# A change to a kernel

A Trainium2 kernel in raw Bass. Each change is traced through the code before it is run; then its result is given, and at the end why.

## The inputs

From the reference program:

~~~python
kernel_name = 'mk_adaln_d1_jaxref_r4_8ba7d6'
~~~

The reference program's inputs, by name, type and shape:

~~~text
L0_attn_x: float32 [1, 4096, 256]
L0_attn_Wq: float32 [256, 256]
L0_attn_Wk: float32 [256, 256]
L0_attn_Wv: float32 [256, 256]
L0_attn_Wo: float32 [256, 256]
L0_ffn_ln_scale: float32 [256]
L0_ffn_ln_bias: float32 [256]
L0_ffn_attn_w: float32 [256, 256]
L0_ffn_attn_b: float32 [256]
L0_ffn_gate_w: float32 [8, 256]
L0_ffn_w1: float32 [8, 256, 1024]
L0_ffn_b1: float32 [8, 1024]
L0_ffn_w2: float32 [8, 1024, 256]
L0_ffn_b2: float32 [8, 256]
L0_ffn_next_w: float32 [256, 256]
L0_ffn_next_b: float32 [256]
L0_c: float32 [1, 256]
L0_wmod: float32 [256, 1536]
~~~

## The kernel

This version passes the check below. Parts that the changes do not touch are left out, as marked.

~~~python
from contextlib import ExitStack
import numpy as np
import concourse.bass as bass
from concourse import mybir
from concourse.alu_op_type import AluOpType as ALU
F32 = mybir.dt.float32
BF16 = mybir.dt.bfloat16
F32R = mybir.dt.float32r
ACT = mybir.ActivationFunctionType
AX_X = mybir.AxisListType.X
P = 128
S = 4096
D = 256
# ... lines 14 to 17 left out
CW = 512
CHUNKS = S // CW
TILES = CW // P
HALF = D // P
# ... lines 22 to 36 left out
VW = HD + 1
# ... lines 38 to 43 left out
FREE = 1
# ... lines 45 to 55 left out
QRING = 6
# ... lines 57 to 133 left out
        after = read_by(banks) if banks else None
# ... lines 135 to 212 left out
def build(nc, x, wqk, wvT, woT, lnsb, attnT, attnb, w1, b1, w2, b2, nextT, nextb, cvec, wmod,
          rope, ident, halves, later, ownrows, out):
    parts = nc.dram_tensor("parts_scratch", [PARTS, 2, HD // 2, 2 * JH, QUADS, S], F32, kind="Internal").ap()
    with ExitStack() as whole:
        def sem(name):
            return whole.enter_context(nc.semaphore(name))
# ... lines 219 to 224 left out
        mod_bc = keep("mod_bc", [P, 6 * D])
# ... lines 226 to 228 left out
        project(nc, sem, bank, whole, dict(
            x=x, wqk=wqk, wvT=wvT, woT=woT, cvec=cvec, wmod=wmod, rope=rope, ident=ident, parts=parts,
            id_f=id_f, mod_bc=mod_bc, mod_col=mod_col, wo_g=wo_g, att_o=att_o, halves=halves, later=later,
            ownrows=ownrows))
        feed(nc, sem, bank, dict(
            x=x, lnsb=lnsb, attnT=attnT, attnb=attnb, w1=w1, b1=b1, w2=w2, b2=b2, nextT=nextT, nextb=nextb,
            id_f=id_f, mod_bc=mod_bc, mod_col=mod_col, wo_g=wo_g, att_o=att_o, out=out))
def begin(engine, *semaphores):
    for s in semaphores:
        engine.sem_inc(s, FREE)
def alone(engine, passed):
    engine.sem_inc(passed, 1)
def project(nc, sem, bank, whole, a):
    with ExitStack() as ctx:
        v_all = ctx.enter_context(nc.sbuf_tensor("v_all", [P, QUADS, S // P, JH, VW], F32))
# ... lines 244 to 247 left out
def project_block(nc, sem, bank, ctx, a, v_all):
# ... lines 249 to 265 left out
    mv = sb("mv", [P, 2, TILES, 2])
    var_e = sb("var_e", [P, 2, TILES])
    rstd = sb("rstd", [P, 2, TILES])
    xn = sb("xn", [P, TILES, D])
# ... lines 270 to 282 left out
    st_done, mv_done, var_done, rstd_done, xn_done = (sem("st_done"), sem("mv_done"), sem("var_done"),
                                                      sem("rstd_done"), sem("xn_done"))
# ... lines 285 to 291 left out
    T_BANKS, V_BANKS, QK_BANKS = (0, 1), (2, 3), 4
# ... lines 293 to 299 left out
    with nc.Block() as block:
        @block.sync
        def _(sp):
            begin(sp, *stored)
            def load_x(i, off):
                if off >= 2:
                    sp.wait_ge(xn_done, TILES * (i * 2 + off - 1))
# ... lines 307 to 317 left out
            def store(i, off, n):
                done = (p1_done, p2_done)[n]
                sp.wait_ge(done, (FREE if n == 1 else 0) + 2 * (i * 2 + off) + 2)
# ... lines 321 to 350 left out
            for n in range(PARTS):
                sp.wait_ge(stored[n], FREE + 16 * STORES * CHUNKS)
        @block.gpsimd
        def _(pool):
# ... lines 355 to 357 left out
            def inverse_std(i, off):
                pool.wait_ge(mv_done, TILES * (i * 2 + off + 1))
                if off >= 2:
                    pool.wait_ge(xn_done, TILES * (i * 2 + off - 1))
                alone(pool, passed_pool)
                nc.gpsimd.tensor_scalar(var_e[:, off % 2, :], mv[:, off % 2, :, 1], EPS, None, ALU.add)\
                    .then_inc(var_done, 1)
                pool.wait_ge(var_done, i * 2 + off + 1)
                nc.gpsimd.tensor_tensor(rstd[:, off % 2, :], var_e[:, off % 2, :], half_neg[:, :], ALU.pow)\
                    .then_inc(rstd_done, 1)
            def by_sin(i, off):
                par = off % 2
                pool.wait_ge(cs_in[par], 16 * (i + off // 2 + 1))
                if off:
                    pool.wait_ge(rot_done, 2 * (i * 2 + off - 1))
                for eo in range(2):
                    pool.wait_ge(qk_ev, 2 * (i * 2 + off) + eo + 1)
                    nc.gpsimd.tensor_tensor(rest[:, par, eo, :, :], qk[:, eo, :, :],
                                            cs[:, par, 1:2, :].broadcast_to([P, 2, CW]), ALU.mult)\
# ... lines 377 to 387 left out
        def _(dve):
            begin(dve, p2_done)
            def moments(i, off):
                par = off % 2
                dve.wait_ge(x_in[par], 16 * (i + off // 2 + 1))
                for t in range(TILES):
                    nc.vector.bn_stats(stats[:, par, t, :], xs[:, par, t, :]).then_inc(st_done, 1)
                for t in range(TILES):
                    dve.wait_ge(st_done, TILES * (i * 2 + off) + t + 1)
                    alone(dve, passed_dve)
                    nc.vector.bn_aggr(mv[:, par, t, :], stats[:, par, t, :]).then_inc(mv_done, 1)
            def normalise(i, off):
                par = off % 2
                dve.wait_ge(rstd_done, i * 2 + off + 1)
                if off:
                    dve.wait_ge(hT_ps, HALF * (i * 2 + off))
                for t in range(TILES):
                    nc.vector.tensor_scalar(xn[:, t, :], xs[:, par, t, :], mv[:, par, t, 0:1],
                                            rstd[:, par, t:t + 1], ALU.subtract, ALU.mult).then_inc(xn_done, 1)
            def by_cos(i, off):
                par = off % 2
                dve.wait_ge(cs_in[par], 16 * (i + off // 2 + 1))
                if off:
                    dve.wait_ge(p2_done, FREE + 2 * (i * 2 + off - 1))
                for eo in range(2):
                    dve.wait_ge(qk_ev, 2 * (i * 2 + off) + eo + 1)
                    nc.vector.tensor_tensor(rot[:, par, eo, :, :], qk[:, eo, :, :],
                                            cs[:, par, 0:1, :].broadcast_to([P, 2, CW]), ALU.mult)\
                        .then_inc(cos_done, 1)
            def rotate(i, off):
                par = off % 2
                dve.wait_ge(sin_done, 2 * (i * 2 + off) + 2)
                dve.wait_ge(cos_done, 2 * (i * 2 + off) + 2)
                for eo in range(2):
                    nc.vector.tensor_tensor(rot[:, par, eo, :, :], rot[:, par, eo, :, :], rest[:, par, 1 - eo, :, :],
                                            ALU.subtract if eo == 0 else ALU.add).then_inc(rot_done, 1)
            def cut(i, off):
                par = off % 2
                dve.wait_ge(rot_done, 2 * (i * 2 + off) + 2)
                dve.wait_ge(stored[1], FREE + 16 * STORES * (i * 2 + off))
                for eo in range(2):
                    dve.wait_ge(p1_done, 2 * (i * 2 + off) + eo + 1)
                    nc.vector.tensor_tensor(pp[1][:, eo, :, :], rot[:, par, eo, :, :], pp[0][:, eo, :, :].bitcast(F32),
                                            ALU.subtract).then_inc(p2_done, 1)
            def modulation():
                dve.wait_ge(mod_ps, 3)
                for n in (1, 2):
                    nc.vector.tensor_copy(a["mod_bc"][:, n * 512:(n + 1) * 512], bank(n - 1)).then_inc(mod_ev, 1)
                for k, plus in ((2, 0.0), (3, 1.0)):
                    nc.vector.tensor_scalar(a["mod_col"][:, 2 * k:2 * k + 2], bank(QK_BANKS)[:, 2 * k:2 * k + 2], plus,
                                            None, ALU.add).then_inc(mod_ev, 1)
                dve.wait_ge(mod_ev, 6)
                nc.vector.tensor_scalar(a["mod_bc"][:, 4 * D:5 * D], a["mod_bc"][:, 4 * D:5 * D], 1.0, None, ALU.add)\
                    .then_inc(mod_ev, 1)
                for n, k in enumerate((2, 5)):
                    gate = a["mod_bc"][:, k * D:(k + 1) * D]
                    nc.vector.tensor_scalar(gate_s[:, n, :], gate, 0.0, 2.0, ALU.is_ge, ALU.mult).then_inc(gate_st, 1)
                    nc.vector.scalar_tensor_tensor(out=gate_m[:, n, :], in0=gate, scalar=-1.0, in1=gate,
                                                   op0=ALU.mult, op1=ALU.max).then_inc(gate_st, 1)
# ... lines 447 to 450 left out
                for n, k in enumerate((2, 5)):
                    nc.vector.scalar_tensor_tensor(out=a["mod_bc"][:, k * D:(k + 1) * D], in0=gate_s[:, n, :],
                                                   scalar=-1.0, in1=gate_m[:, n, :], op0=ALU.add, op1=ALU.mult)\
                        .then_inc(gate_st, 1)
                dve.wait_ge(gate_st, 8)
                for h in range(HALF):
                    nc.vector.tensor_tensor(a["wo_g"][:, h, :], w_o[:, h, :], a["mod_bc"][:, 2 * D:3 * D], ALU.mult)\
# ... lines 458 to 460 left out
            nc.vector.tensor_scalar(c_inv[:, :], c_exp[:, :], 1.0, None, ALU.add).then_inc(silu_s, 1)
# ... lines 462 to 464 left out
            nc.vector.tensor_tensor(c_silu[:, :], c_col[:, :], c_exp[:, :], ALU.mult).then_inc(silu_s, 1)
            moments(0, 0)
            normalise(0, 0)
            dve.wait_ge(mod_ps, 1)
            for k, plus in ((0, 0.0), (1, 1.0)):
                nc.vector.tensor_scalar(a["mod_col"][:, 2 * k:2 * k + 2], bank(QK_BANKS)[:, 2 * k:2 * k + 2], plus,
                                        None, ALU.add).then_inc(mod_ev, 1)
            dve.wait_ge(silu_s, 3)
            dve.wait_ge(ones_set, 1)
            for h in range(HALF):
                nc.vector.tensor_scalar(c_wide[:, h, :], ones[:, :], c_silu[:, h:h + 1], None, ALU.mult)\
                    .then_inc(silu_s, 1)
            def slot(i, off):
                if off:
                    rotate(i, off - 1)
                if off + 1 < CHUNKS:
                    normalise(i, off + 1)
# ... lines 482 to 492 left out
        def _(act):
# ... lines 494 to 520 left out
            def part1(i, off):
                act.wait_ge(stored[0], FREE + 16 * STORES * (i * 2 + off))
                act.wait_ge(p2_done, FREE + 2 * (i * 2 + off))
# ... lines 524 to 538 left out
        def _(pe):
            def mod_columns(chunks):
                for k, m in chunks:
                    for half in range(HALF):
                        for h in range(HALF):
                            col = m * D + half * P
                            mm = nc.tensor.matmul(bank(QK_BANKS)[:, 2 * k + half:2 * k + half + 1],
                                                  w_m[:, h, col:col + P], c_silu[:, h:h + 1],
                                                  start=(h == 0), stop=(h == HALF - 1))
                mm.then_inc(mod_ps, 1)
            def turn(i, off):
                pe.wait_ge(xn_done, TILES * (i * 2 + off + 1))
                if off:
                    pe.wait_ge(hT_ev, HALF * (i * 2 + off))
                for h in range(HALF):
                    for t in range(TILES):
                        mm = nc.tensor.transpose(bank(T_BANKS[h])[:, t * P:(t + 1) * P], xn[:, t, h * P:(h + 1) * P],
                                                 a["id_f"][:, :])
                    mm.then_inc(hT_ps, 1)
            def slot(i, off):
# ... lines 559 to 561 left out
                for eo in range(2):
                    if off:
                        pe.wait_ge(qk_ev, 2 * (i * 2 + off - 1) + eo + 1)
                    for b in range(2):
                        for h in range(HALF):
                            mm = nc.tensor.matmul(bank(QK_BANKS + 2 * eo + b), w_qk[:, h, eo, b, :],
                                                  hT[:, off % 2, h, :], start=(h == 0), stop=(h == HALF - 1))
                    mm.then_inc(qk_ps, 1)
# ... lines 570 to 575 left out
                for t in range(TILES):
                    for h in range(HALF):
                        mm = nc.tensor.matmul(bank(V_BANKS[t // 2])[:, (t % 2) * D:(t % 2 + 1) * D],
                                              hT[:, off % 2, h, t * P:(t + 1) * P], w_v[:, h, :],
                                              start=(h == 0), stop=(h == HALF - 1))
                    mm.then_inc(v_ps, 1)
# ... lines 582 to 592 left out
            for n in (1, 2):
                for h in range(HALF):
                    mm = nc.tensor.matmul(bank(n - 1), c_wide[:, h, :], w_m[:, h, n * 512:(n + 1) * 512],
                                          start=(h == 0), stop=(h == HALF - 1))
            mm.then_inc(mod_ps, 1)
            pe.wait_ge(qk_ev, 2 * CHUNKS)
            mod_columns(((2, 3), (3, 4)))
def attend_block(nc, sem, bank, ctx, a, v_all):
# ... lines 601 to 627 left out
    with nc.Block() as block:
        @block.sync
        def _(sp):
# ... lines 631 to 646 left out
            def spread(n):
                sp.wait_ge(act_read, ACT_AT["turn", n, None])
                for r in range(RTILES):
                    rows = slice(r * RT + KROWS, r * RT + ROWS)
                    for t in range(TILES):
                        first = (t * RTILES + r) * MCOLS
                        sp.dma_start(q_aug[rows, n % QRING, :, t * P:(t + 1) * P].bitcast(F32),
                                     m_rows[first:first + MCOLS, n % 2, :].unsqueeze(1)
                                     .broadcast_to([MCOLS, JP, P])).then_inc(rows_in[n % QRING], 16)
# ... lines 656 to 661 left out
            for r in range(RTILES):
                rows = slice(r * RT + KROWS, r * RT + ROWS)
                for b in range(JP):
                    sp.dma_start(k_aug[rows, b, :, :].bitcast(F32), prob[0:MCOLS, 0, b:b + 1, :]
                                 .broadcast_to([MCOLS, KRING, CW])).then_inc(ones_put, 16)
# ... lines 667 to 682 left out
        def _(pe):
# ... lines 684 to 689 left out
            def scores(s, b, banks, after):
# ... lines 691 to 697 left out
                for r in range(RTILES):
                    rows = slice(r * RT, r * RT + ROWS)
                    mm = nc.tensor.matmul(bank(banks[r])[:, q0:CW], keys[rows], q_aug[rows, n % QRING, b, q0:CW],
                                          start=True, stop=True)
                    if t < 0:
                        mm.then_inc(score_done, 1)
                if t >= 0:
                    for half in range(RTILES):
                        for r in range(RTILES):
                            tile = slice(r * RT, (r + 1) * RT)
                            mm = nc.tensor.matmul(bank(banks[r])[:, q0:q0 + P], id_h[tile, half, :],
                                                  later_h[tile, half, :], start=False, stop=True, skip_group_check=True)
                            if half:
                                mm.then_inc(score_done, 1)
            def most(i, banks, after):
# ... lines 713 to 720 left out
                for r in range(RTILES):
                    rows = slice(r * RT, r * RT + KROWS)
                    mm = nc.tensor.matmul(bank(banks[r])[:, 0:width], q_aug[rows, n % QRING, b, t * P:(t + 1) * P],
                                          k_aug[rows, b, key_slot(n, kc)[0], 0:width], start=True, stop=True)
                    if not unit_diag(i):
                        mm.then_inc(most_done, 1)
                if unit_diag(i):
                    for half in range(RTILES):
                        for r in range(RTILES):
                            tile = slice(r * RT, (r + 1) * RT)
                            mm = nc.tensor.matmul(bank(banks[r])[:, t * P:width], later_h[tile, half, :],
                                                  id_h[tile, half, :], start=False, stop=True, skip_group_check=True)
                            if half:
                                mm.then_inc(most_done, 1)
# ... lines 735 to 739 left out
            def norm(n, banks, after):
                pe.wait_ge(act_read, ACT_AT["out", n, None])
                banks_read(after)
                for t in range(TILES):
                    mm = nc.tensor.transpose(bank(banks[0])[:, t * P:(t + 1) * P], o_sb[:, n % 2, t * P:(t + 1) * P],
                                             a["id_f"][:, :])
                mm.then_inc(norm_done, 1)
            def values(s):
# ... lines 748 to 753 left out
                for j in range(JH):
                    mm = nc.tensor.matmul(pv[32 * j:32 * j + VW, q0:CW], v_all[:, g, kb, j, :],
                                          prob[:, s % PROBS, j, q0:CW], start=(kb == 0), stop=(s == LAST[n]),
                                          skip_group_check=True)
                mm.then_inc(pv_done, 1)
# ... lines 759 to 803 left out
        def _(dve):
# ... lines 805 to 808 left out
                                        ALU.max).then_inc(dve_read, 1)
            def negate(n):
                c = TASKS[n][1]
                dve.wait_ge(dve_read, DVE_AT["most", LAST_UNIT[n], RTILES - 1])
                nc.vector.tensor_reduce(nm[:, n % QRING, :, :, :].rearrange("p r b t -> p (r b t)"),
                                        mx[:, n % QRING, :, :, :, 0:c + 1].rearrange("p r b t k -> p (r b t) k"),
                                        AX_X, ALU.max, negate=True).then_inc(nm_done, 1)
            def norm(n, from_bank):
                g, c = TASKS[n]
                dve.wait_ge(norm_done, n + 1)
                blocks = bank(from_bank).rearrange("p (t j v) -> p t j v", t=TILES, j=JH)
                nc.vector.reciprocal(l_inv[:, n % 2, :, :, :], blocks[:, :, :, HD:HD + 1]).then_inc(linv_done, 1)
                dve.wait_ge(linv_done, n + 1)
                nc.vector.tensor_tensor(
                    a["att_o"][:, c * TILES:(c + 1) * TILES, g * JH * HD:(g + 1) * JH * HD]
                    .rearrange("p t (j d) -> p t j d", j=JH),
                    blocks[:, :, :, 0:HD], l_inv[:, n % 2, :, :, :].broadcast_to([P, TILES, JH, HD]),
                    ALU.mult).then_inc(dve_read, 1)
            nc.vector.memset(pv, 0.0).then_inc(pv_zero, 1)
            for item in DVE_ORDER:
                if item[0] == "most":
                    most(*item[1:])
                elif item[0] == "nm":
                    negate(item[1])
                else:
                    norm(item[1], item[3])
        @block.gpsimd
        def _(pool):
            nc.gpsimd.memset(nm_p[:, :, :].bitcast(F32), 0.0).then_inc(pad_set, 1)
            pool.wait_ge(pad_set, 1)
            pool.wait_ge(masks_in, 32)
            nc.gpsimd.tensor_copy(id_h[:, :, :].rearrange("p h c -> p (h c)"), o_sb[:, 0, 0:RTILES * P])\
                .then_inc(masks_cut, 1)
            nc.gpsimd.tensor_copy(later_h[:, :, :].rearrange("p h c -> p (h c)"), o_sb[:, 1, 0:RTILES * P])\
                .then_inc(masks_cut, 1)
            def cut(n):
                hi, lo = [nm_p[:, n % QRING, 0:NMROWS]
                          .rearrange("p (t r n b) -> p n r b t", r=RTILES, n=PARTS, b=JP)[:, m] for m in range(PARTS)]
                pool.wait_ge(nm_done, n + 1)
                nc.gpsimd.tensor_copy(hi, nm[:, n % QRING, :, :, :]).then_inc(cut_done, 1)
                pool.wait_ge(cut_done, 2 * n + 1)
                nc.gpsimd.tensor_tensor(lo, nm[:, n % QRING, :, :, :], hi.bitcast(F32), ALU.subtract).then_inc(cut_done, 1)
            for n in range(len(TASKS)):
                cut(n)
def feed(nc, sem, bank, a):
    with ExitStack() as ctx:
        x1 = ctx.enter_context(nc.sbuf_tensor("x1", [P, S // P, D], F32))
        xaT = a["att_o"][:, :, :].rearrange("p (c h t) d -> p c h (t d)", c=CHUNKS, h=HALF)
        def weights(name, shape, dt=F32):
            return ctx.enter_context(nc.sbuf_tensor(name, shape, dt))
        e = dict(w1_s=weights("w1_s", [P, HALF, HID]), w2_s=weights("w2_s", [P, HK, D]),
                 w1_p=[weights(f"w1_{part}", [P, HALF, HID], F32R) for part in ("hi", "lo")],
                 w2_p=[weights(f"w2_{part}", [P, HK, D], F32R) for part in ("hi", "lo")])
        for name in ("w1_in", "w2_in", "w1_hi", "w1_lo", "w2_hi", "w2_lo"):
            e[name] = sem(f"{name}_done")
        with ExitStack() as mine:
            mix_block(nc, sem, bank, mine, a, x1, xaT, e)
        with ExitStack() as mine:
            expert_block(nc, sem, bank, mine, a, x1, xaT, e)
def mix_block(nc, sem, bank, ctx, a, x1, xaT, e):
    def sb(name, shape, dt=F32):
        return ctx.enter_context(nc.sbuf_tensor(name, shape, dt))
    w_a = sb("w_a", [P, HALF, D])
    ab_col = sb("ab_col", [P, HALF])
    ln_col = sb("ln_col", [P, 2 * HALF])
    half_neg = sb("half_neg2", [P, TILES])
    xs = sb("xs2", [P, 2, TILES, D])
    oc = sb("oc", [P, 2, TILES, D])
    oT = sb("oT", [P, 2, HALF, CW])
    stats = sb("stats2", [P, 2, 2, TILES, 6])
    mv = sb("mv2", [P, 2, 2, TILES, 2])
    var_e = sb("var_e2", [P, 2, 2, TILES])
    rstd = sb("rstd2", [P, 2, 2, TILES])
    xn = sb("xn2", [P, 2, 2, TILES, D])
    h2 = sb("h2", [P, 2, TILES, D])
    h2T = sb("h2T", [P, 2, HALF, CW])
    x3T = sb("x3T", [P, HALF, CW])
    passed_dve, passed_pool, passed_sp = sem("m_passed_dve"), sem("m_passed_pool"), sem("m_passed_sp")
    w_in, x_in, o_in = sem("m_w_in"), [sem("m_x_in0"), sem("m_x_in1")], [sem("m_o_in0"), sem("m_o_in1")]
    half_set = sem("m_half_set")
# ... lines 889 to 895 stand in the diff
    SLOTS = CHUNKS + 2
    def there(i, off):
        return not isinstance(i, int) or 0 <= off < CHUNKS
    def slots(engine, slot):
        for s in range(2):
            slot(0, s)
        with engine.Fori(0, 2) as i:
            for off in (2, 3):
                slot(i, off)
        for s in range(6, SLOTS):
            slot(0, s)
    with nc.Block() as block:
        @block.sync
        def _(sp):
            def load_o(i, off):
                if off >= 2:
                    sp.wait_ge(oT_ps, HALF * (i * 2 + off - 1))
                    alone(sp, passed_sp)
                sp.dma_start(oc[:, off % 2, :, :], a["att_o"][:, bass.ds((i * 2 + off) * TILES, TILES), :])\
                    .then_inc(o_in[off % 2], 16)
            def load_x(i, off):
                if off >= 2:
                    sp.wait_ge(x1_done, FREE + 2 * (i * 2 + off - 1))
                    alone(sp, passed_sp)
                sp.dma_start(xs[:, off % 2, :, :],
                             a["x"][0, bass.ds((i * 2 + off) * CW, CW), :].rearrange("(t p) d -> p t d", p=P))\
                    .then_inc(x_in[off % 2], 16)
            load_o(0, 0)
            load_x(0, 0)
            load_o(0, 1)
            load_x(0, 1)
            sp.dma_start(e["w1_s"][:, :, :], a["w1"][0].rearrange("(h p) n -> p h n", p=P)).then_inc(e["w1_in"], 16)
            sp.dma_start(e["w2_s"][:, :, :], a["w2"][0].rearrange("(k p) n -> p k n", p=P)).then_inc(e["w2_in"], 16)
            sp.dma_start(w_a[:, :, :], a["attnT"].rearrange("(h p) n -> p h n", p=P)).then_inc(w_in, 16)
            sp.dma_start(ab_col[:, :], a["attnb"]).then_inc(w_in, 16)
            sp.dma_start(ln_col[:, :], a["lnsb"]).then_inc(w_in, 16)
            with sp.Fori(0, CHUNKS // 2 - 1) as i:
                for off in (2, 3):
                    load_o(i, off)
                    load_x(i, off)
            for par in range(2):
                sp.wait_ge(o_in[par], 16 * CHUNKS // 2)
                sp.wait_ge(x_in[par], 16 * CHUNKS // 2)
        @block.tensor
        def _(pe):
            begin(pe, at_ps, x3_ps)
            def turn(i, off, banks, at, done):
                for h in range(HALF):
                    for t in range(TILES):
                        mm = nc.tensor.transpose(bank(banks[h])[:, t * P:(t + 1) * P], at[:, t, h * P:(h + 1) * P],
                                                 a["id_f"][:, :])
                    mm.then_inc(done, 1)
            def turn_o(i, off):
                pe.wait_ge(o_in[off % 2], 16 * (i + off // 2 + 1))
                if off:
                    pe.wait_ge(oT_ev, HALF * (i * 2 + off))
                if off >= 3:
                    pe.wait_ge(xa_done, FREE + HALF * (i * 2 + off - 3))
                turn(i, off, O_BANKS, oc[:, off % 2], oT_ps)
            def slot(i, off):
                if there(i, off):
                    pe.wait_ge(oT_ev, HALF * (i * 2 + off + 1))
                    pe.wait_ge(x1_done, FREE + 2 * (i * 2 + off))
                    for t in range(TILES):
                        for h in range(HALF):
                            mm = nc.tensor.matmul(bank(WO_BANKS[t // 2])[:, (t % 2) * D:(t % 2 + 1) * D],
                                                  oT[:, off % 2, h, t * P:(t + 1) * P], a["wo_g"][:, h, :],
                                                  start=(h == 0), stop=(h == HALF - 1))
                        if t % 2:
                            mm.then_inc(wo_ps, 1)
                back = (i, off - 2)
                if there(*back):
                    pe.wait_ge(xn_done[1], FREE + TILES * (i * 2 + off - 1))
                    pe.wait_ge(x3T_ev, FREE + HALF * (i * 2 + off - 2))
                    turn(*back, X3_BANKS, xn[:, 1, off % 2], x3_ps)
                if there(i, off + 1):
                    turn_o(i, off + 1)
                if there(i, off - 1):
                    pe.wait_ge(h2_done, i * 2 + off)
                    if off >= 2:
                        pe.wait_ge(h2T_ev, HALF * (i * 2 + off - 1))
                    turn(i, off - 1, H_BANKS, h2[:, (off - 1) % 2], h2_ps)
                if there(*back):
                    pe.wait_ge(w_in, 48)
                    pe.wait_ge(x3T_ev, FREE + HALF * (i * 2 + off - 1))
                    if there(i, off + 1):
                        pe.wait_ge(oT_ev, HALF * (i * 2 + off + 2))
                    for m in range(HALF):
                        if not there(i, off + 1):
                            pe.wait_ge(xa_done, FREE + HALF * (off - 3) + m + 1)
                        for h in range(HALF):
                            mm = nc.tensor.matmul(bank(O_BANKS[m]), w_a[:, h, m * P:(m + 1) * P],
                                                  x3T[:, h, :], start=(h == 0), stop=(h == HALF - 1))
                        mm.then_inc(at_ps, 1)
            turn_o(0, 0)
            slots(pe, slot)
        @block.scalar
        def _(act):
            begin(act, x3T_ev)
            def take_o(i, off):
                if off >= 2:
                    act.wait_ge(wo_ps, 2 * (i * 2 + off - 1))
                for h in range(HALF):
                    act.wait_ge(oT_ps, HALF * (i * 2 + off) + h + 1)
                    nc.scalar.activation(oT[:, off % 2, h, :], bank(O_BANKS[h]), ACT.Copy).then_inc(oT_ev, 1)
            def slot(i, off):
                if there(i, off - 2):
                    act.wait_ge(at_ps, FREE + HALF * (i * 2 + off - 2))
                    for h in range(HALF):
                        act.wait_ge(x3_ps, FREE + HALF * (i * 2 + off - 2) + h + 1)
                        nc.scalar.activation(x3T[:, h, :], bank(X3_BANKS[h]), ACT.Identity,
                                             bias=ln_col[:, HALF + h:HALF + h + 1], scale=ln_col[:, h:h + 1])\
                            .then_inc(x3T_ev, 1)
                if there(i, off + 1):
                    take_o(i, off + 1)
                if there(i, off - 1):
                    if off >= 2:
                        act.wait_ge(xa_done, FREE + HALF * (i * 2 + off - 2))
                    for h in range(HALF):
                        act.wait_ge(h2_ps, HALF * (i * 2 + off - 1) + h + 1)
                        nc.scalar.activation(h2T[:, (off - 1) % 2, h, :], bank(H_BANKS[h]), ACT.Copy)\
                            .then_inc(h2T_ev, 1)
                if off == SLOTS - 4:
                    act.wait_ge(e["w1_in"], 16)
                    for h in range(HALF):
                        nc.scalar.activation(e["w1_p"][0][:, h, :], e["w1_s"][:, h, :], ACT.Copy).then_inc(e["w1_hi"], 1)
                if off == SLOTS - 3:
                    act.wait_ge(e["w2_in"], 16)
                    for ks in K_HALVES:
                        nc.scalar.activation(e["w2_p"][0][:, ks, :], e["w2_s"][:, ks, :], ACT.Copy)\
                            .then_inc(e["w2_hi"], 1)
            take_o(0, 0)
            act.wait_ge(w_in, 48)
            slots(act, slot)
        @block.vector
        def _(dve):
            begin(dve, x1_done, xa_done, xn_done[1])
            dve.wait_ge(w_in, 48)
            def moments(k, i, off, src):
                par = off % 2
                for t in range(TILES):
                    nc.vector.bn_stats(stats[:, k, par, t, :], src(t)).then_inc(st_done[k], 1)
                for t in range(TILES):
                    dve.wait_ge(st_done[k], TILES * (i * 2 + off) + t + 1)
                    alone(dve, passed_dve)
                    nc.vector.bn_aggr(mv[:, k, par, t, :], stats[:, k, par, t, :]).then_inc(mv_done[k], 1)
            def normalise(k, i, off, src):
                par = off % 2
                dve.wait_ge(rstd_done[k], i * 2 + off + 1)
# ... lines 1045 to 1050 stand in the diff
                    dve.wait_ge(x_in[par], 16 * (i + off // 2 + 1))
                    for b in range(2):
                        dve.wait_ge(wo_ps, 2 * (i * 2 + off) + b + 1)
                        nc.vector.tensor_tensor(
                            x1[:, bass.ds((i * 2 + off) * TILES + 2 * b, 2), :],
                            bank(WO_BANKS[b]).rearrange("p (t d) -> p t d", t=2),
                            xs[:, par, 2 * b:2 * b + 2, :], ALU.add).then_inc(x1_done, 1)
                    dve.wait_ge(x1_done, FREE + 2 * (i * 2 + off) + 2)
                    alone(dve, passed_dve)
                    tile = lambda t: x1[:, bass.ds((i * 2 + off) * TILES + t, 1), :].rearrange("p o d -> p (o d)")
                    moments(0, i, off, tile)
                if there(i, off - 1):
# ... lines 1063 to 1071 stand in the diff
                    normalise(1, i, off - 1, lambda t: h2[:, last, t, :])
                if there(i, off - 2):
                    dve.wait_ge(h2T_ev, HALF * (i * 2 + off - 1))
                    for m in range(HALF):
                        dve.wait_ge(at_ps, FREE + HALF * (i * 2 + off - 2) + m + 1)
                        nc.vector.scalar_tensor_tensor(
                            out=xaT[:, bass.ds(i * 2 + off - 2, 1), m, :].rearrange("p o s -> p (o s)"), in0=bank(O_BANKS[m]),
                            scalar=ab_col[:, m:m + 1], in1=h2T[:, par, m, :], op0=ALU.add, op1=ALU.add)\
                            .then_inc(xa_done, 1)
            slots(dve, slot)
        @block.gpsimd
        def _(pool):
            nc.gpsimd.memset(half_neg[:, :], -0.5).then_inc(half_set, 1)
            pool.wait_ge(half_set, 1)
# ... lines 1086 to 1093 stand in the diff
                pool.wait_ge(var_done[k], i * 2 + off + 1)
                nc.gpsimd.tensor_tensor(rstd[:, k, par, :], var_e[:, k, par, :], half_neg[:, :], ALU.pow)\
                    .then_inc(rstd_done[k], 1)
            def slot(i, off):
                par = off % 2
                if there(i, off):
# ... lines 1100 to 1117 stand in the diff
                nc.gpsimd.tensor_tensor(e["w1_p"][1][:, h, :], e["w1_s"][:, h, :], e["w1_p"][0][:, h, :].bitcast(F32),
                                        ALU.subtract).then_inc(e["w1_lo"], 1)
            for n, ks in enumerate(K_HALVES):
                pool.wait_ge(e["w2_hi"], n + 1)
                nc.gpsimd.tensor_tensor(e["w2_p"][1][:, ks, :], e["w2_s"][:, ks, :], e["w2_p"][0][:, ks, :].bitcast(F32),
                                        ALU.subtract).then_inc(e["w2_lo"], 1)
def expert_block(nc, sem, bank, ctx, a, x1, xaT, early):
    def sb(name, shape, dt=F32):
        return ctx.enter_context(nc.sbuf_tensor(name, shape, dt))
    HB = 4
    MB = 2
    TE = CW // MB
    w1_s, w1_p, w2_s, w2_p = early["w1_s"], early["w1_p"], early["w2_s"], early["w2_p"]
    b1_s = sb("b1_s", [P, 2, HK])
    b2_s = sb("b2_s", [P, 2, HALF])
    w_n = sb("w_n", [P, HALF, D])
    w_n_p = [sb(f"w_n_{part}", [P, HALF, D], F32R) for part in ("hi", "lo")]
    nb_bc = sb("nb_bc", [P, D])
    xe_p = [sb(f"xe_{part}", [P, HALF, MB, TE], F32R) for part in ("hi", "lo")]
    hid = sb("hid", [P, HB, CW])
    hid_p = [sb(f"hid_{part}", [P, HK, CW], F32R) for part in ("hi", "lo")]
    eoT = sb("eoT", [P, HALF, CW])
    eo_p = [sb(f"eo_{part}", [P, HALF, CW], F32R) for part in ("hi", "lo")]
    y = sb("y", [P, 2, 2, D])
    yg = sb("yg", [P, 2, 2, D])
    w_in, w_cut = sem("e_w_in"), sem("e_w_cut")
    passed_sp, passed_pool, passed_dve = sem("e_passed_sp"), sem("e_passed_pool"), sem("e_passed_dve")
    w1_in, w2_in, w1_hi, w1_lo, w2_hi, w2_lo = (early["w1_in"], early["w2_in"], early["w1_hi"], early["w1_lo"],
                                                early["w2_hi"], early["w2_lo"])
    b1_in, b2_in = [sem("b1_in0"), sem("b1_in1")], [sem("b2_in0"), sem("b2_in1")]
    x_hi, x_lo = sem("x_hi_done"), sem("x_lo_done")
    h_ps, h_act, h_hi, h_lo = sem("h_ps"), sem("h_act"), sem("h_hi_done"), sem("h_lo_done")
    e_ps, e_ev, e_hi, e_lo = sem("e_ps"), sem("e_ev"), sem("e_hi_done"), sem("e_lo_done")
    n_ps, y_pre, y_act, y_gate, y_done = sem("n_ps"), sem("y_pre"), sem("y_act"), sem("y_gate"), sem("y_done")
    y_out = [sem("y_out0"), sem("y_out1")]
    PASSES = ((0, 0), (0, 1), (1, 0))
    def product(out, lhs, rhs, start, stop):
        for n, (p, q) in enumerate(PASSES):
            mm = nc.tensor.matmul(out, lhs(p), rhs(q), start=start and n == 0, stop=stop and n == len(PASSES) - 1)
        return mm
    def slots(engine, slot):
        slot(0, 0)
        with engine.Fori(0, EXPERTS // 2 - 1) as i:
            for off in (1, 2):
                slot(i, off)
        for e in (EXPERTS - 1, EXPERTS):
            slot(0, e)
    with nc.Block() as block:
        @block.sync
        def _(sp):
            begin(sp, y_pre, y_done, *y_out)
            def load_1(i, off):
                if off:
                    sp.wait_ge(w1_lo, 2 * (i * 2 + off))
                    alone(sp, passed_sp)
                    sp.dma_start(w1_s[:, :, :],
                                 a["w1"][bass.ds(i * 2 + off, 1), :, :].rearrange("o (h p) n -> p (o h) n", p=P))\
                        .then_inc(w1_in, 16)
                if off >= 2:
                    sp.wait_ge(h_act, HK * (i * 2 + off - 1))
                    alone(sp, passed_sp)
                sp.dma_start(b1_s[:, off % 2, :], a["b1"][bass.ds(i * 2 + off, 1), :, :].rearrange("o p k -> p (o k)"))\
                    .then_inc(b1_in[off % 2], 16)
            def load_2(i, off):
                if off:
                    sp.wait_ge(w2_lo, 2 * (i * 2 + off))
                    alone(sp, passed_sp)
                    sp.dma_start(w2_s[:, :, :],
                                 a["w2"][bass.ds(i * 2 + off, 1), :, :].rearrange("o (k p) n -> p (o k) n", p=P))\
                        .then_inc(w2_in, 16)
                if off >= 2:
                    sp.wait_ge(e_ev, HALF * (i * 2 + off - 1))
                    alone(sp, passed_sp)
                sp.dma_start(b2_s[:, off % 2, :], a["b2"][bass.ds(i * 2 + off, 1), :, :].rearrange("o p k -> p (o k)"))\
                    .then_inc(b2_in[off % 2], 16)
            def slot(i, off):
                if off < EXPERTS - 1:
                    load_1(i, off + 1)
                    load_2(i, off + 1)
                if off:
                    e = i * 2 + off - 1
                    for b in range(MB):
                        sp.wait_ge(y_done, FREE + 2 * e + b + 1)
# ... lines 1201 to 1206 left out
            sp.dma_start(nb_bc[:, :], a["nextb"].rearrange("(a n) -> a n", a=1).broadcast_to([P, D])).then_inc(w_in, 16)
            slots(sp, slot)
            for b in range(MB):
                sp.wait_ge(y_out[b], FREE + 16 * EXPERTS)
        @block.tensor
        def _(pe):
            def slot(i, off):
                e = i * 2 + off
                if off < EXPERTS:
                    pe.wait_ge(w1_lo, 2 * (e + 1))
                    pe.wait_ge(x_lo, e + 1)
                    for k in range(HK):
                        if off or k >= HB:
                            pe.wait_ge(h_act, e * HK + k - HB + 1)
                        for h in range(HALF):
                            mm = product(bank(k % HB), lambda p: w1_p[p][:, h, k * P:(k + 1) * P],
                                         lambda q: xe_p[q][:, h, :, :].rearrange("p m s -> p (m s)"),
                                         h == 0, h == HALF - 1)
                        mm.then_inc(h_ps, 1)
                if off:
# ... lines 1227 to 1229 left out
                    pe.wait_ge(y_pre, FREE + 2 * (e - 1))
                    for b in range(MB):
                        for t in range(2):
                            tok = (2 * b + t) * P
                            for h in range(HALF):
                                mm = product(bank(6 + b)[:, t * D:(t + 1) * D], lambda p: eo_p[p][:, h, tok:tok + P],
                                             lambda q: w_n_p[q][:, h, :], h == 0, h == HALF - 1)
                        mm.then_inc(n_ps, 1)
                if off < EXPERTS:
# ... lines 1239 to 1241 left out
                    for m in range(HALF):
                        for k in range(HK):
                            if m == 0:
                                pe.wait_ge(h_lo, e * HK + k + 1)
                            mm = product(bank(4 + m), lambda p: w2_p[p][:, k, m * P:(m + 1) * P],
                                         lambda q: hid_p[q][:, k, :], k == 0, k == HK - 1)
                        mm.then_inc(e_ps, 1)
            slots(pe, slot)
        @block.scalar
        def _(act):
            def high(to, src, done):
                nc.scalar.activation(to, src, ACT.Copy).then_inc(done, 1)
# ... lines 1254 to 1263 left out
            def slot(i, off):
# ... lines 1265 to 1281 left out
                if off:
                    for b in range(MB):
                        act.wait_ge(y_pre, FREE + 2 * (e - 1) + b + 1)
                        act.wait_ge(y_done, FREE + 2 * (e - 1))
# ... lines 1286 to 1288 left out
        def _(dve):
            def cut_x(i, off):
# ... lines 1291 to 1299 left out
                nc.vector.tensor_tensor(lo, tokens, hi.bitcast(F32), ALU.subtract).then_inc(x_lo, 1)
            def slot(i, off):
                e = i * 2 + off
                if off < EXPERTS:
                    if off:
                        dve.wait_ge(e_ps, HALF * e)
                    for k in range(HK):
                        dve.wait_ge(h_hi, e * HK + k + 1)
                        nc.vector.tensor_tensor(hid_p[1][:, k, :], hid[:, k % HB, :], hid_p[0][:, k, :].bitcast(F32),
                                                ALU.subtract).then_inc(h_lo, 1)
                if off < EXPERTS - 1:
                    cut_x(i, off + 1)
                if off:
                    for b in range(MB):
                        dve.wait_ge(n_ps, 2 * (e - 1) + b + 1)
                        dve.wait_ge(y_out[b], FREE + 16 * (e - 1))
                        nc.vector.tensor_tensor(y[:, b, :, :], bank(6 + b).rearrange("p (t d) -> p t d", t=2),
                                                nb_bc[:, :].unsqueeze(1).broadcast_to([P, 2, D]), ALU.add)\
                            .then_inc(y_pre, 1)
                    for b in range(MB):
                        dve.wait_ge(y_act, 2 * (e - 1) + b + 1)
                        nc.vector.tensor_tensor(yg[:, b, :, :], yg[:, b, :, :],
                                                a["mod_bc"][:, 5 * D:6 * D].unsqueeze(1).broadcast_to([P, 2, D]),
                                                ALU.mult).then_inc(y_gate, 1)
                    for b in range(MB):
                        dve.wait_ge(y_gate, 2 * (e - 1) + b + 1)
                        nc.vector.tensor_tensor(y[:, b, :, :], yg[:, b, :, :],
                                                x1[:, bass.ds((e - 1) * 2 + 16 * b, 2), :], ALU.add).then_inc(y_done, 1)
                if off < EXPERTS:
                    dve.wait_ge(b2_in[off % 2], 16 * (i + off // 2 + 1))
                    for m in range(HALF):
                        dve.wait_ge(e_ps, HALF * e + m + 1)
                        nc.vector.tensor_scalar(eoT[:, m, :], bank(4 + m), b2_s[:, off % 2, m:m + 1], None, ALU.add)\
# ... lines 1333 to 1336 left out
                        nc.vector.tensor_tensor(eo_p[1][:, m, :], eoT[:, m, :], eo_p[0][:, m, :].bitcast(F32),
                                                ALU.subtract).then_inc(e_lo, 1)
# ... lines 1339 to 1342 left out
            nc.vector.tensor_tensor(w_n_p[1][:, :, :], w_n[:, :, :], w_n_p[0][:, :, :].bitcast(F32), ALU.subtract)\
# ... lines 1344 to 1346 left out
        def _(pool):
            def slot(i, off):
                e = i * 2 + off
                if 0 < off < EXPERTS:
                    pool.wait_ge(e_ps, HALF * e)
                    for half, ks in enumerate(K_HALVES):
                        pool.wait_ge(w2_hi, 2 * e + half + 1)
                        nc.gpsimd.tensor_tensor(w2_p[1][:, ks, :], w2_s[:, ks, :], w2_p[0][:, ks, :].bitcast(F32),
                                                ALU.subtract).then_inc(w2_lo, 1)
                if off < EXPERTS - 1:
                    pool.wait_ge(h_ps, HK * (e + 1))
                    for h in range(HALF):
                        pool.wait_ge(w1_hi, 2 * (e + 1) + h + 1)
                        nc.gpsimd.tensor_tensor(w1_p[1][:, h, :], w1_s[:, h, :], w1_p[0][:, h, :].bitcast(F32),
                                                ALU.subtract).then_inc(w1_lo, 1)
# ... lines 1362 to 1413 left out
~~~

## The check

Each version is built for the chip and then run in the instruction-level simulator with its race detector on. The run must end, and the outputs must be finite and agree with the reference within bounds. A version can fail by a data race, a semaphore race, a deadlock, NaN or inf, wrong values, a read of memory that it has not written, or a refusal by the build. The simulator fills memory that was never written with NaN and refuses most reads of bytes that still belong to an earlier tile. The race detector takes semaphore waits and drains, with what follows from them, as order. Queue order serves between TensorE's matmuls and transposes, except in the row-tile case below; on another engine it does not order a compute instruction's write after an earlier compute instruction's read, whatever the distance. It also counts as data races, when nothing orders them, two engines on one PSUM bank and 32-partition quadrant, reads included; two matmuls from different row tiles of one tiling mode into one bank and quadrant; and two Pool instructions in which different Q7 cores both read or both write the same 16 partitions, the cores being counted from each operand's start partition. A wait on an engine's compute instruction covers its earlier compute instructions. Most reads of SBUF or PSUM bytes last written under another tensor's name are refused, padding included.

## Change 1, to the kernel above

~~~diff
--- before.py
+++ after.py
@@ -889,7 +889,7 @@
     oT_ps, oT_ev, wo_ps, x1_done = sem("oT_ps"), sem("oT_ev"), sem("wo_ps"), sem("x1_done")
     st_done, mv_done, var_done, rstd_done, xn_done = (
         [sem(f"m_{name}{k}") for k in range(2)] for name in ("st_done", "mv_done", "var_done", "rstd_done", "xn_done"))
-    scaled, h2_done = sem("m_scaled"), sem("h2_done")
+    h2_done = sem("h2_done")
     h2_ps, x3_ps, h2T_ev, x3T_ev, at_ps, xa_done = (sem("h2_ps"), sem("x3_ps"), sem("h2T_ev"), sem("x3T_ev"),
                                                     sem("at_ps"), sem("xa_done"))
     O_BANKS, H_BANKS, X3_BANKS, WO_BANKS = (0, 1), (2, 3), (4, 5), (6, 7)
@@ -1045,6 +1045,22 @@
                 for t in range(TILES):
                     nc.vector.tensor_scalar(xn[:, k, par, t, :], src(t), mv[:, k, par, t, 0:1],
                                             rstd[:, k, par, t:t + 1], ALU.subtract, ALU.mult).then_inc(xn_done[k], 1)
+            def scale_and_shift(i, off, src):
+                par = off % 2
+                for t in range(TILES):
+                    dve.wait_ge(mv_done[0], TILES * (i * 2 + off) + t + 1)
+                    nc.vector.scalar_tensor_tensor(out=xn[:, 0, par, t, :], in0=src(t), scalar=mv[:, 0, par, t, 0:1],
+                                                   in1=a["mod_bc"][:, 4 * D:5 * D], op0=ALU.subtract, op1=ALU.mult)\
+                        .then_inc(xn_done[0], 1)
+                dve.wait_ge(rstd_done[0], i * 2 + off + 1)
+                if off >= 2:
+                    dve.wait_ge(h2_ps, HALF * (i * 2 + off - 1))
+                for t in range(TILES):
+                    dve.wait_ge(xn_done[0], TILES * (i * 2 + off) + t + 1)
+                    mm = nc.vector.scalar_tensor_tensor(out=h2[:, par, t, :], in0=xn[:, 0, par, t, :],
+                                                        scalar=rstd[:, 0, par, t:t + 1], in1=a["mod_bc"][:, 3 * D:4 * D],
+                                                        op0=ALU.mult, op1=ALU.add)
+                mm.then_inc(h2_done, 1)
             def slot(i, off):
                 par, last = off % 2, (off - 1) % 2
                 if there(i, off):
@@ -1063,9 +1079,7 @@
                     dve.wait_ge(h2_done, i * 2 + off)
                     moments(1, i, off - 1, lambda t: h2[:, last, t, :])
                 if there(i, off):
-                    if off >= 2:
-                        dve.wait_ge(scaled, i * 2 + off - 1)
-                    normalise(0, i, off, tile)
+                    scale_and_shift(i, off, tile)
                 if there(i, off - 1):
                     if off >= 2:
                         dve.wait_ge(x3_ps, FREE + HALF * (i * 2 + off - 2))
@@ -1086,8 +1100,10 @@
             def inverse_std(k, i, off):
                 par = off % 2
                 pool.wait_ge(mv_done[k], TILES * (i * 2 + off + 1))
-                if off >= 2 or (k == 1 and off >= 1):
-                    pool.wait_ge(xn_done[k], (FREE if k else 0) + TILES * (i * 2 + off - 1))
+                if k == 0 and off >= 2:
+                    pool.wait_ge(h2_done, i * 2 + off - 1)
+                if k == 1 and off >= 1:
+                    pool.wait_ge(xn_done[1], FREE + TILES * (i * 2 + off - 1))
                 alone(pool, passed_pool)
                 nc.gpsimd.tensor_scalar(var_e[:, k, par, :], mv[:, k, par, :, 1], EPS, None, ALU.add)\
                     .then_inc(var_done[k], 1)
@@ -1100,18 +1116,6 @@
                     inverse_std(0, i, off)
                 if there(i, off - 1):
                     inverse_std(1, i, off - 1)
-                if there(i, off):
-                    pool.wait_ge(xn_done[0], TILES * (i * 2 + off + 1))
-                    if off >= 2:
-                        pool.wait_ge(h2_ps, HALF * (i * 2 + off - 1))
-                        pool.wait_ge(xn_done[1], FREE + TILES * (i * 2 + off - 1))
-                    nc.gpsimd.tensor_tensor(
-                        h2[:, par, :, :], xn[:, 0, par, :, :],
-                        a["mod_bc"][:, 4 * D:5 * D].unsqueeze(1).broadcast_to([P, TILES, D]), ALU.mult).then_inc(scaled, 1)
-                    pool.wait_ge(scaled, i * 2 + off + 1)
-                    nc.gpsimd.tensor_tensor(
-                        h2[:, par, :, :], h2[:, par, :, :],
-                        a["mod_bc"][:, 3 * D:4 * D].unsqueeze(1).broadcast_to([P, TILES, D]), ALU.add).then_inc(h2_done, 1)
             slots(pool, slot)
             for h in range(HALF):
                 pool.wait_ge(e["w1_hi"], h + 1)
~~~

### Trace

1. The diff, hunk by hunk.
   - Semaphores: `m_scaled` goes and `h2_done` stays.
   - DVE: new `scale_and_shift` reads `x1` tiles, `mv[:,0]`, `rstd[:,0]` and `mod_bc` chunks 3 and 4. It writes `xn[:,0]` and `h2`, increments `xn_done[0]` and `h2_done`, and waits on `mv_done[0]`, `rstd_done[0]`, `h2_ps` and `xn_done[0]`.
   - DVE slot: `normalise(0, ...)` and its `scaled` wait are replaced by the new call.
   - Pool `inverse_std`: for k=0 the wait moves from `xn_done[0]` to `h2_done`; k=1 keeps its wait.
   - Pool slot: the multiply and add into `h2` go, with waits on `xn_done[0]`, `h2_ps`, `xn_done[1]` and `scaled`.
   - No PSUM bank or shape changes.

2. Arithmetic and operands. The old path made `((x - mean) * rstd) * chunk4 + chunk3`. The new first instruction has `op0=ALU.subtract, op1=ALU.mult`, giving `(x - mean) * chunk4`. The second has `op0=ALU.mult, op1=ALU.add`, giving `xn * rstd + chunk3`. Both agree up to rounding.
   Each `out`, `in0` and `in1` is [128, 256] fp32 and each `scalar` is [128, 1]. The Trainium skill's VectorE page allows a [P, 1] scalar and asks that two SBUF inputs start in one quadrant; every operand starts at partition 0. The form already stands in the `xaT` instruction, with a pointer scalar and a register-valued wait in front. `mod_bc` is written in the earlier block, chunk 4 with its `+ 1.0` there. `tile` is bound under the same `there(i, off)` condition.

3. Counts. `h2_done` gains one per chunk from `mm.then_inc(h2_done, 1)`, as the Pool add gave. `xn_done[0]` gains four per chunk, and `begin(dve, x1_done, xa_done, xn_done[1])` gives it no FREE. At chunk 0 the self-waits are 1..4, at chunk 3 (i=0, off=3) 13..16, at chunk 7 29..32. The increments reach exactly those, all from DVE in issue order, so different increments cannot meet one wait. `h2_done` likewise has one incrementing engine.

4. Read-after-write on DVE. Does queue order have to serve here? The VectorE page says a same-engine read-after-write is not safe without a wait.
   - `mv` is read after `dve.wait_ge(mv_done[0], TILES * (i * 2 + off) + t + 1)`.
   - `xn` is read after the matching `xn_done[0]` wait, tile by tile.
   - `rstd` is read after `dve.wait_ge(rstd_done[0], i * 2 + off + 1)`.
   - `x1` is covered by `dve.wait_ge(x1_done, FREE + 2 * (i * 2 + off) + 2)` earlier in the slot.
   - `h2` is read in the next slot after `dve.wait_ge(h2_done, i * 2 + off)`. Only tile 3 increments, but a wait on it covers tiles 0 to 2. PE's `pe.wait_ge(h2_done, i * 2 + off)` covers its transposes the same way.

5. Overwriting `h2[:, par]`. Chunk 2 reuses chunk 0's half. PE read that half in `turn(i, off - 1, H_BANKS, ...)` of slot 1. The new wait `dve.wait_ge(h2_ps, HALF * (i * 2 + off - 1))` is 2 at chunk 2 and 14 at chunk 7, the count after chunks 0 and 5 respectively.
   DVE itself also reads chunk 0's `h2`, in `moments(1, ...)` and `normalise(1, ...)` of slot 1, and the Pool wait on `xn_done[1]` that guarded this is gone. Is the later DVE write then unordered? Queue order does not serve. In slot 2, however, `moments(0, ...)` issues `bn_stats` and then runs `dve.wait_ge(st_done[k], TILES * (i * 2 + off) + t + 1)`. Those increments belong to instructions issued after slot 1's `normalise(1)`, so the wait covers those reads.

6. Overwriting `xn[:, 0, par]`. The only reader now is the second DVE instruction two chunks earlier; PE reads `xn[:, 1, ...]`. The same `st_done[0]` wait covers that reader, so losing `scaled` leaves no gap.

7. Overwriting `mv[:, 0, par]` and `stats`. `bn_aggr` for chunk 2 overwrites values that Pool read for chunk 0 and that DVE read as its scalar. Pool's read precedes `rstd_done` for chunk 0, awaited by DVE in `scale_and_shift(0, 0)`. DVE's own reads fall under the chunk 2 `st_done` wait. For `stats`, the chunk 0 `mv_done` waits precede the chunk 2 `bn_stats`.

8. Overwriting `rstd[:, 0, par]` and `var_e`. Is the old `xn_done[0]` wait still needed? It would now mark only the first half, which does not read `rstd`. The new `pool.wait_ge(h2_done, i * 2 + off - 1)` is 1 at chunk 2, meaning all four second-half instructions of chunk 0 are done. At chunk 7 it is 6, covering chunk 5. For `var_e`, Pool's `pow` of chunk 0 came before `rstd_done`, which DVE awaited before raising `h2_done`. For k=1, `xn_done[1]` at `FREE + TILES * (i * 2 + off - 1)` is the old expression, still reached.

9. Could the engines block each other? In slot n, DVE does `moments(0, n)`, `moments(1, n-1)`, `scale_and_shift(n)`, then `normalise(1, n-1)`. Pool does `inverse_std(0, n)` and then `inverse_std(1, n-1)`.
   - Pool's first step needs `mv_done[0]` of n and `h2_done` of n-2, both raised before DVE waits on `rstd_done[0]` of n. Its second needs `mv_done[1]` of n-1 and the normalise of n-3, also earlier.
   - DVE's `h2_ps` wait needs PE's turn of chunk n-2 in PE slot n-1. DVE already passed `wo_ps` of slot n, which PE raises after that turn.
   - Slot 0 has no chunk -1, and slots 8 and 9 skip `scale_and_shift`; slot 8's `h2_done` wait is 8, the final total.

10. Removed Pool waits and leftover names. After the slots Pool does only the `w1`/`w2` cuts, which wait on `w1_hi` and `w2_hi`; they touch none of these buffers. Every use of `scaled` in the block stands in removed lines.

11. Forecast. No fault emerged. The riskiest new access is the DVE write of `h2[:, par, t, :]` over bytes that PE and DVE read two chunks earlier. It is closed by `dve.wait_ge(h2_ps, HALF * (i * 2 + off - 1))` for PE and by the `st_done[0]` wait in `moments(0, ...)` for DVE. The version should pass.

Verdict before the run: it passes the check (chance of passing: 91 in 100).

### Result

The version passed the check. It also gave the right result on a Trainium2 chip.

## Why change 1 passed

A near version failed with a data race:

~~~text
RaceCondition: Single-core race (core 0)
READ(mv2) without proper synchronization with prior op WRITE(mv2) which is DVE instruction #2574, but this READ is only synchronized with DVE instructions through #2573.
Prior Instruction I-27171 : DVE BNStatsAggregate out=[dt.float32@mv2_set:[[32, 128], [1, 2]]] in=[dt.float32@stats2_set:[[96, 128], [1, 6]]]  update:S[m_mv_done0]++1
[cut]
~~~

From that version to this one:

~~~diff
--- before.py
+++ after.py
@@ -1049,4 +1049,5 @@
                 par = off % 2
                 for t in range(TILES):
+                    dve.wait_ge(mv_done[0], TILES * (i * 2 + off) + t + 1)
                     nc.vector.scalar_tensor_tensor(out=xn[:, 0, par, t, :], in0=src(t), scalar=mv[:, 0, par, t, 0:1],
                                                    in1=a["mod_bc"][:, 4 * D:5 * D], op0=ALU.subtract, op1=ALU.mult)\
@@ -1100,6 +1101,8 @@
                 par = off % 2
                 pool.wait_ge(mv_done[k], TILES * (i * 2 + off + 1))
-                if off >= 2 or (k == 1 and off >= 1):
-                    pool.wait_ge(xn_done[k], (FREE if k else 0) + TILES * (i * 2 + off - 1))
+                if k == 0 and off >= 2:
+                    pool.wait_ge(h2_done, i * 2 + off - 1)
+                if k == 1 and off >= 1:
+                    pool.wait_ge(xn_done[1], FREE + TILES * (i * 2 + off - 1))
                 alone(pool, passed_pool)
                 nc.gpsimd.tensor_scalar(var_e[:, k, par, :], mv[:, k, par, :, 1], EPS, None, ALU.add)\
~~~

It could most easily have broken at the DVE read of `mv[:, 0, par, t, 0:1]`. In the earlier kernel `normalise` first ran `dve.wait_ge(rstd_done[k], ...)`. Pool raises `rstd_done` only after `pool.wait_ge(mv_done[k], ...)`, so that wait also ordered the read after `bn_aggr`. The change moves the subtraction ahead of the `rstd_done` wait, and `dve.wait_ge(mv_done[0], TILES * (i * 2 + off) + t + 1)` replaces the lost order.

The near version lacks that line. It also keeps Pool's old `xn_done[0]` wait, but for k=0 that wait first runs at chunk 2 and guards only Pool's own writes, so it does not bear on this fault. Its message names a `BNStatsAggregate` that writes `mv2` and increments `m_mv_done0`, followed by an unsynchronised read. The reader is cut off. Pool's read of `mv` has its own `mv_done` wait and `normalise(1, ...)` reads the k=1 part, which leaves the first `scalar_tensor_tensor` of chunk 0. There the last `st_done[0]` wait covers the four `bn_stats` but no `bn_aggr`, which fits coverage ending at #2573. From slot 1 on, the `st_done[1]` waits of `moments(1, ...)` stand between and cover the k=0 `bn_aggr`.

The deciding rule is the check's: the race detector takes semaphore waits and drains as order, and none that covers this write stood between it and its read. The Trainium skill's VectorE page likewise says that DVE's own pipeline drain does not make a same-engine read-after-write safe. Its stale reads were measured between consecutive instructions and went away with one DVE instruction in between; here three stand between each `bn_aggr` and its read, so the page does not show that the near version would read stale bytes on a chip. The passing version also ran correctly on the chip; the near version on a chip is not run.

The trace in hindsight. Step 4 decided it: it pairs the `mv` read with the `mv_done[0]` wait, the line whose absence failed the near version.

One number is false. Step 5 says the `h2_ps` wait "is 2 at chunk 2 and 14 at chunk 7". With HALF = 2, `HALF * (i * 2 + off - 1)` is 2 at chunk 2 and 12 at chunk 7, which is the count after chunk 5. The conclusion stands.

Step 11 ranked the `h2` overwrite as riskiest; the near run shows the `mv` read was the exposed one. The pass settles the doubts of steps 5 to 9 for the simulator. Step 2 used printed lines of `modulation`, part of which is left out.

To carry over. When a DVE computation is split so that part of it moves ahead of a wait on another engine, check which earlier DVE writes that wait also ordered, and in the first slot too, where neighbouring waits may be missing.
